# A change to a kernel

A Trainium2 kernel in Tile for eight cores. Each change is traced through the code before it is run; then its result is given, and at the end why.

## The inputs

The reference program's inputs, by name, type and shape, before any split over the cores:

~~~text
x: bfloat16 [2708, 512]
adj: bfloat16 [2708, 2708]
L1_gnn_Wks: bfloat16 [8, 512, 64]
L1_gnn_Wqs: bfloat16 [8, 512, 64]
L1_gnn_Wvs: bfloat16 [8, 512, 64]
L1_gnn_Wo: bfloat16 [8, 64, 512]
L2_gnn_W1: bfloat16 [512, 512]
L2_gnn_b1: bfloat16 [512]
L2_gnn_W3: bfloat16 [512, 512]
L2_gnn_b3: bfloat16 [512]
L2_gnn_Wf: bfloat16 [512, 512]
L2_gnn_bf: bfloat16 [512]
L3_gnn_W: bfloat16 [512, 512]
L3_gnn_b: bfloat16 [512]
~~~

## The kernel

This version passes the check below.

~~~python
from concourse import mybir
import concourse.bass as bass
from concourse.masks import make_identity
A = mybir.ActivationFunctionType
O = mybir.AluOpType
X = mybir.AxisListType
BF = mybir.dt.bfloat16
F32 = mybir.dt.float32
N = 2708
D = 512
T3 = 3
R = 339
NC = 8
P = 115
QO = (0, 112, 224)
QW = (112, 112, 115)
NB = 22
TB = ((0, 7), (7, 14), (14, 22))
CP = 352
NE = 5
W2 = NC * CP
RP = 340
GRP = [list(range(8))]
ET = mybir.EngineType
SUM_MIN, SUM_MAX = 1e-30, 1e30
SYNC = mybir.DependencyInfo(mybir.DependencyClass.Sync, mybir.DependencyReason.DATA)
def input_shard_spec():
    return {}
def kernel(tc, ins, outs):
    with tc.sbuf_pool(name="sb", bufs=1) as sb, tc.psum_pool(name="ps", bufs=2) as pp:
        with tc.manual_schedule(engines={ET.PE, ET.Activation, ET.DVE, ET.Pool}):
            good, redo = body(tc, ins, outs, sb, pp)
        with tc.If(good < 128):
            redo()
def body(tc, ins, outs, sb, pp):
    nc = tc.nc
    out = outs[0]
    x, adj = ins["x"], ins["adj"]
    pid_s = nc.sync.partition_id()
    start_s = nc.sync.snap((pid_s >> 1) * 677 + (pid_s % 2) * 338).with_bounds(min_val=0, max_val=N - R)
    pid_v = nc.vector.partition_id()
    xo = sb.tile([P, T3, D], BF, name="xo")
    adjn = sb.tile([P, T3, W2], BF, name="adjn", tag="big")
    def cols(t):
        return slice(QO[t], QO[t] + QW[t])
    def zero_pads(flat):
        v = flat.rearrange("p (k c) -> p k c", c=2 * CP)
        nc.gpsimd.memset(v[:, :, R : CP + 1], 0.0)
        nc.gpsimd.memset(v[:, :, CP + R : 2 * CP], 0.0)
    def load_adj(dst, t):
        rows = adj[bass.ds(start_s + QO[t], P), :].rearrange("p (k c) -> p k c", k=4)
        dst = dst.rearrange("p (k c) -> p k c", k=4)
        return [
            nc.sync.dma_start(out=dst[:, :, 0:R], in_=rows[:, :, 0:R]),
            nc.sync.dma_start(out=dst[:, :, CP + 1 : CP + R], in_=rows[:, :, R : 2 * R - 1]),
        ]
    for t in range(T3):
        xr = x[bass.ds(start_s + QO[t], QW[t]), :]
        nc.sync.dma_start(out=xo[: QW[t], t, :], in_=xr)
    for t in range(T3):
        zero_pads(adjn[:, t, :])
    for t in range(2):
        load_adj(adjn[:, t, :], t)
    ones = sb.tile([128, 512], BF, name="ones")
    nc.vector.memset(ones[:], 1.0)
    ident = sb.tile([128, 128], BF, name="ident")
    make_identity(nc, ident[:])
    mhalf = sb.tile([P, 8], F32, name="mhalf")
    nc.vector.memset(mhalf[:], -0.5)
    act0 = sb.tile([P, 8], F32, name="act0")
    HW = 4 * P
    emall = sb.tile([128, NE, 2 * HW + 16], BF, name="em")
    em = [emall[:, i, :] for i in range(NE)]
    vx = [sb.tile([128, 4, 132], BF, name=f"vx{q}") for q in range(T3)]
    kT = sb.tile([128, T3, 4, 128], BF, name="kT")
    rec = sb.tile([P, T3, NC], F32, name="rec")
    rdeg0 = sb.tile([P, T3], F32, name="rdeg0")
    nc.gpsimd.memset(rec[:], 1.0)
    nc.gpsimd.memset(rdeg0[:], 1.0)
    for v in vx:
        nc.gpsimd.memset(v[:], 1.0)
    nc.gpsimd.memset(kT[:, 2], 0.0)
    nc.scalar.activation(act0[:], mhalf[:], A.Exp)
    def s_tile():
        return pp.tile([128, 2, 512], F32, name="s_ps", tag="s")
    def m_tile(k, shape=None, dt=F32):
        if k == "c":
            return c_tile(shape, dt)
        return pp.tile(shape or [128, 512], dt, name=f"m{k}_ps", tag=f"m{k}", bufs=1)
    def c_tile(shape=None, dt=F32):
        return pp.tile(shape or [128, 512], dt, name="c_ps", tag="c")
    warm = m_tile(0)
    def keep_warm(n, first=False):
        for i in range(n):
            nc.tensor.matmul(warm[:, 8:512], ones[:, 0:128], ones[:, 0:504], start=first and i == 0, stop=True, skip_group_check=True)
    keep_warm(14, True)
    h = [sb.tile([128, D], BF, name=f"h{q}") for q in range(T3)]
    nc.gpsimd.memset(h[2][96:128, :], 0.0)
    mv = sb.tile([P, T3, 2], F32, name="mv")
    rstd = sb.tile([P, T3, 2], F32, name="rstd")
    def ln_stats(src, t, shift=True):
        w = QW[t]
        st = sb.tile([P, 6], F32, name="st", tag="st", bufs=3)
        nc.vector.bn_stats(st[:w], src[:w, t, :])
        nc.vector.bn_aggr(mv[:w, t, :], st[:w])
        nc.vector.tensor_scalar(mv[:w, t, 1:2], mv[:w, t, 1:2], 1e-5, None, O.add)
        nc.gpsimd.tensor_tensor(rstd[:w, t, 0:1], mv[:w, t, 1:2], mhalf[:w, 0:1], O.pow)
        if shift:
            nc.gpsimd.tensor_scalar(rstd[:w, t, 1:2], mv[:w, t, 0:1], rstd[:w, t, 0:1], -1.0, O.mult, O.mult)
    def ln_dve(src, t):
        w = QW[t]
        nc.vector.tensor_scalar(h[t][:w], src[:w, t, :], mv[:w, t, 0:1], rstd[:w, t, 0:1], O.subtract, O.mult)
    def ln_act(src, t):
        w = QW[t]
        return nc.scalar.activation(h[t][:w], src[:w, t, :], A.Relu, bias=rstd[:w, t, 1:2], scale=rstd[:w, t, 0:1])
    def send(cc, k, dst, src, repeat="R p f -> S p R f"):
        inc = cc.remote_dma_broadcast_einops(dst, src, remote_sem=cc.sems[k], repeat=repeat)
        cc.wait_inc(cc.sems[k], inc, acquire=[dst])
    ROWS = "R b i f -> S (R i) b f"
    def nrows(q):
        return 16 * (TB[q][1] - TB[q][0])
    def send_rows(cc, q, dst, halves=(2,)):
        b0, b1 = TB[q]
        cuts = (b0, b0 + 4, b1) if q in halves else (b0, b1)
        for i in range(len(cuts) - 1):
            rows = h[q][16 * (cuts[i] - b0) : 16 * (cuts[i + 1] - b0), :]
            send(cc, q + i, dst[:, cuts[i] : cuts[i + 1], :], rows.rearrange_multi_partition("(b i) f -> b i f", i=16), ROWS)
    g1 = sb.tile([128, NB, D], BF, name="g1")
    g2 = sb.tile([128, NC * T3 * 528], BF, name="g2")
    vall = g2[:, 0 : NB * 528].rearrange("p (b c) -> p b c", b=NB)
    g2y = vall[:, :, 0:D]
    g2o = g2[:].rearrange("p (r t f) -> p r t f", r=NC, t=T3)
    maskn = sb.tile([128, T3, W2], BF, name="maskn")
    incT = sb.tile([128, NB, RP], BF, name="incT")
    adjT = sb.tile([128, NB, RP], BF, name="adjT")
    cnt = sb.tile([P, T3], F32, name="cnt")
    sv = sb.tile([P, T3], F32, name="sv")
    dsv = sb.tile([P, T3, P], BF, name="dsv")
    def count(t):
        nc.vector.tensor_scalar(maskn[:P, t, :], adjp[:, t, :], 0.0, 0.0, O.is_gt, O.add, accum_out=cnt[:, t : t + 1])
        nc.gpsimd.tensor_scalar(sv[:, t : t + 1], cnt[:, t : t + 1], 1e-24, None, O.max)
        nc.gpsimd.tensor_tensor(sv[:, t : t + 1], sv[:, t : t + 1], mhalf[:, 0:1], O.pow)
    def diag_s(t):
        nc.vector.tensor_scalar(dsv[:, t, :], ident[:P, :P], sv[:, t : t + 1], None, O.mult)
    adjp = sb.tile([P, T3, W2], BF, name="adjp", tag="late")
    def perm(t):
        nc.vector.tensor_copy(adjp[:, t, :].rearrange("p (b r i) -> p b r i", b=NB, r=NC), adjn[:, t, :].rearrange("p (r b i) -> p b r i", b=NB, r=NC))
    def key_block(rows, b):
        return rows[:, 128 * b : 128 * b + 128]
    slots = {}
    def tr_evict(k, dstT, eng):
        q, g = k // 3, k % 3
        tl = slots[k]
        cp = nc.scalar.copy if eng == "A" else nc.vector.tensor_copy
        w = QW[q]
        if g < 2:
            d = dstT[:, 8 * g : 8 * g + 8, cols(q)].rearrange("p (a b) c -> p a b c", a=2)
            cp(d, tl[:, :, 0 : 4 * w].rearrange("p a (b c) -> p a b c", b=4))
        else:
            for a, n in ((0, 4), (1, 2)):
                b0 = 8 * g + 4 * a
                cp(dstT[:, b0 : b0 + n, cols(q)], tl[a][:, 0 : n * w].rearrange("p (b c) -> p b c", b=n))
    def tr_mm(k, with_mask):
        q, g = k // 3, k % 3
        tl = slots[k]
        w = QW[q]
        for i in range(8 if g < 2 else 6):
            bank = tl[:, i // 4, :] if g < 2 else tl[i // 4]
            o = bank[:, (i % 4) * w : (i % 4 + 1) * w]
            if with_mask:
                nc.tensor.matmul(o, key_block(maskn[:w, q, :], 8 * g + i), dsv[:w, q, :w], start=False, stop=True, skip_group_check=True)
            else:
                nc.tensor.matmul(o, key_block(adjp[:w, q, :], 8 * g + i), ident[:w, :w], start=(i % 4 == 0), stop=True, skip_group_check=True)
    def tr_adj(k, eng):
        slots[k] = s_tile() if k % 3 < 2 else [c_tile(), c_tile()]
        tr_mm(k, False)
        tr_evict(k, adjT, eng)
    def tr_inc(k, eng):
        tr_mm(k, True)
        tr_evict(k, incT, eng)
    x1 = sb.tile([P, T3, D], F32, name="x1")
    rs = sb.tile([P, T3], F32, name="rs")
    svb = sb.tile([P, T3], BF, name="svb")
    def row_sum(t):
        scratch = emall[:P].rearrange("p n c -> p (n c)")[:, 0:W2]
        nc.scalar.activation(scratch, adjp[:, t, :], A.Copy, accum_out=rs[:, t : t + 1])
    def row_degree(t):
        nc.gpsimd.tensor_scalar(svb[:, t : t + 1], sv[:, t : t + 1], 1.0, None, O.mult)
        nc.gpsimd.tensor_scalar(sv[:, t : t + 1], svb[:, t : t + 1], 1.0, None, O.mult)
        nc.gpsimd.tensor_scalar(rdeg0[:, t : t + 1], cnt[:, t : t + 1], sv[:, t : t + 1], rs[:, t : t + 1], O.mult, O.add)
    lasts = []
    with tc.collective(replica_groups=GRP, shared_outs=[g1[:]], sems=3) as cc:
        for t in range(T3):
            ln_stats(xo, t)
        for t in range(T3):
            lasts.append(ln_act(xo, t))
            send_rows(cc, t, g1, ())
        perm(0)
        count(0)
        tr_adj(0, "A")
        tr_adj(1, "A")
        keep_warm(4)
        perm(1)
        diag_s(0)
        tr_inc(0, "A")
        count(1)
        nc.gpsimd.memset(emall[:, :, 6 * P - 18 :], 0.0)
        tr_adj(2, "D")
        tr_inc(1, "A")
        row_sum(0)
        row_degree(0)
        tr_adj(3, "A")
        tr_inc(2, "D")
        diag_s(1)
    def wdma(out_, in_, after):
        d = nc.sync.dma_start(out=out_, in_=in_)
        tc.add_manual_dep(d.ins, after.ins.name, SYNC, reason="loads behind the gathers")
    def load_wh(name, ap):
        w = sb.tile([128, 4, NC, 64], BF, name=name)
        for c in range(4):
            wdma(w[:, c], ap.rearrange("h (p c) k -> c p h k", c=4)[c], last_h)
        return w
    last_h = lasts[-1]
    wk = load_wh("wk", ins["L1_gnn_Wks"])
    wv = sb.tile([128, NC, 4, 64], BF, name="wv")
    wdma(wv[:].rearrange("p h c k -> p h (c k)"), ins["L1_gnn_Wvs"].rearrange("h (p c) k -> p h (c k)", c=4), last_h)
    for d in load_adj(adjn[:, 2, :], 2):
        tc.add_manual_dep(d.ins, last_h.ins.name, SYNC, reason="loads behind the gathers")
    wq = load_wh("wq", ins["L1_gnn_Wqs"])
    def late_weights(after):
        bvec = sb.tile([128, 2, 4], BF, name="bvec")
        brow = sb.tile([1, 2, D], BF, name="brow")
        b13 = sb.tile([128, 2, 4], F32, name="b13")
        ws = []
        aps = (
            ("wo", ins["L1_gnn_Wo"].rearrange("h k f -> (h k) f")),
            ("w1", ins["L2_gnn_W1"]), ("w3", ins["L2_gnn_W3"]), ("wf", ins["L2_gnn_Wf"]), ("wl", ins["L3_gnn_W"]),
        )
        late = sb.tile([128, len(aps), 4, D], BF, name="late", tag="late")
        for i, (name, ap) in enumerate(aps):
            w = late[:, i]
            wdma(w, ap.rearrange("(c p) f -> p c f", p=128), after)
            ws.append(w)
            if i == 0:
                wdma(bvec[:, 0, :], ins["L2_gnn_b1"].rearrange("(c p) -> p c", p=128), after)
                wdma(bvec[:, 1, :], ins["L2_gnn_b3"].rearrange("(c p) -> p c", p=128), after)
                wdma(brow[:, 0, :], ins["L2_gnn_bf"].rearrange("(o f) -> o f", o=1), after)
                wdma(brow[:, 1, :], ins["L3_gnn_b"].rearrange("(o f) -> o f", o=1), after)
        return ws, bvec, brow, b13
    mrow = sb.tile([P, T3], F32, name="mrow")
    dm = sb.tile([P, T3, P], BF, name="dm")
    dz = sb.tile([128, RP], BF, name="dz")
    id16 = sb.tile([128, 16], BF, name="id16")
    mb = sb.tile([128, RP], BF, name="mb")
    zb = sb.tile([128, RP], BF, name="zb")
    f0_ = sb.tile([P, W2 // 2], BF, name="f0", tag="e0", bufs=1)
    f1 = sb.tile([P, T3, W2 // 4], BF, name="f1", tag="th", bufs=1)
    def tie_rows(t):
        hw = W2 // 4
        v = f1[:, t, :]
        f0 = maskn[:P, 2, 0 : W2 // 2] if t == 2 else f0_[:]
        nc.vector.tensor_tensor(f0[:], adjp[:, t, 0 : W2 // 2], adjp[:, t, W2 // 2 :], O.max)
        yield
        nc.vector.tensor_tensor(v, f0[:, 0:hw], f0[:, hw:], O.max)
        yield
        nc.vector.tensor_tensor(v[:, 0:352], v[:, 0:352], v[:, 352:704], O.max)
        nc.vector.tensor_tensor(v[:, 0:176], v[:, 0:176], v[:, 176:352], O.max)
        yield
        nc.vector.tensor_reduce(mrow[:, t : t + 1], v[:, 0:176], X.X, O.max)
        nc.vector.tensor_scalar(mrow[:, t : t + 1], mrow[:, t : t + 1], 1.0, None, O.max)
        nc.vector.tensor_scalar(dm[:, t, :], ident[:P, :P], mrow[:, t : t + 1], None, O.mult)
    def tie_id():
        nc.vector.tensor_copy(id16[:], ident[:, bass.ds(nc.vector.snap(pid_v * 16), 16)])
    def tie_bcast(ts, k):
        pm = m_tile(k)
        for t in ts:
            nc.tensor.matmul(pm[:, cols(t)], ones[: QW[t], 0:128], dm[: QW[t], t, : QW[t]], start=(t == ts[0]), stop=True, skip_group_check=True)
        c = slice(QO[ts[0]], QO[ts[-1]] + QW[ts[-1]])
        nc.vector.tensor_copy(mb[:, c], pm[:, c])
        nc.vector.tensor_scalar(zb[:, c], mb[:, c], 1.0, None, O.is_equal)
        c = slice(c.start, c.stop - c.stop % 16)
        v = [z[:, c].rearrange("p (b i) -> p b i", i=16) for z in (dz, zb)]
        nc.vector.tensor_tensor(v[0], v[1], id16[:].unsqueeze(1).to_broadcast([128, (c.stop - c.start) // 16, 16]), O.mult)
        if ts[-1] == 2:
            nc.vector.tensor_tensor(dz[:, 336:R], zb[:, 336:R], id16[:, 0:3], O.mult)
    flatm = maskn[:].rearrange("p t f -> p (t f)")
    tT = [flatm[:, NB * QO[q] : NB * (QO[q] + QW[q])].rearrange("p (b c) -> p b c", b=NB) for q in range(T3)]
    def tie_mask(q, t):
        w, (b0, b1) = QW[q], TB[t]
        nc.vector.tensor_tensor(
            tT[q][:, b0:b1], adjT[:, b0:b1, cols(q)], mb[:, cols(q)].unsqueeze(1).to_broadcast([128, b1 - b0, w]), O.is_equal
        )
        if t == q:
            base = NB * QO[q] + b0 * w
            blk = flatm[:, base : base + 7 * (w + 16)].rearrange("p (b c) -> p b c", b=7)[:, :, 0:16]
            nc.vector.tensor_tensor(blk, blk, dz[:, QO[q] : QO[q] + 112].rearrange("p (b i) -> p b i", i=16), O.max)
            if q == 2:
                blk = tT[q][:, NB - 1, 112:115]
                nc.vector.tensor_tensor(blk, blk, dz[:, 336:R], O.max)
    qT = sb.tile([128, T3, 4, P], BF, name="qT")
    kall = sb.tile([128, T3, 4, NC * 128], BF, name="kall", tag="big")
    def rows_T(src, w, k, relu=False):
        pt = m_tile(k, [128, 4, 256], BF)
        hT = sb.tile([128, 4, P], BF, name="hT", tag="hT", bufs=2)
        for c in range(4):
            part = src[:, c::4] if relu else src[:, c * 128 : (c + 1) * 128]
            nc.tensor.matmul(pt[:, c, 0:w], part, ident[:w, :w], is_transpose=True, start=True, stop=True)
        if relu:
            nc.vector.tensor_scalar(hT[:, :, 0:w], pt[:, :, 0:w], 0.0, None, O.max)
        else:
            nc.vector.tensor_copy(hT[:, :, 0:w], pt[:, :, 0:w])
        return hT[:, :, 0:w]
    def l0_part(ps, q, a, b):
        for i in range(a, b):
            nc.tensor.matmul(ps[: QW[q], :], incT[:, i, cols(q)], g1[:, i, :], start=(i == 0), stop=(i == NB - 1))
    x1_keep = nc.dram_tensor("x1_keep", [P, T3, D], F32).ap()
    def l0_fin(ps, q):
        w = QW[q]
        nc.vector.reciprocal(rdeg0[:w, q : q + 1], rdeg0[:w, q : q + 1])
        nc.vector.scalar_tensor_tensor(x1[:w, q, :], ps[:w, :], rdeg0[:w, q : q + 1], xo[:w, q, :], O.mult, O.add)
        nc.sync.dma_start(out=x1_keep[:w, q, :], in_=x1[:w, q, :])
        ln_stats(x1, q, False)
    def proj_T(w, hT, k, done, cuts=(1,)):
        pk = m_tile(k)
        n = hT.shape[2]
        for j in range(4):
            for c in range(4):
                nc.tensor.matmul(
                    pk[:, j * n : (j + 1) * n], w[:, c, 2 * j : 2 * j + 2, :].rearrange("p h k -> p (h k)"), hT[:, c, :],
                    start=(c == 0 and j == 0), stop=(c == 3), skip_group_check=True,
                )
            if j in cuts:
                yield
        done(pk[:, 0 : 4 * n].rearrange("p (j q) -> p j q", j=4))
        yield
    def project(cc, q, ks, with_z=True, q_first=False):
        w = QW[q]
        hT = rows_T(h[q][:w], w, ks[0], True)
        yield
        def k_done(pk):
            n = nrows(q)
            kv = kT[:, q, :, 0:n].rearrange("p j (i b) -> p j b i", i=16)
            nc.vector.tensor_copy(kv[:, :, 0:7], pk[:, :, 0:112].rearrange("p j (b i) -> p j b i", b=7))
            if w > 112:
                nc.vector.tensor_copy(kv[:, :, 7, 0 : w - 112], pk[:, :, 112:w])
            send(cc, 2 * q, kall[:, q, :, 0 : NC * n].rearrange("p j (r c) -> p j r c", r=NC), kT[:, q, :, 0:n], "R p j f -> S p j R f")
        def q_done(pq):
            if not with_z:
                nc.vector.tensor_copy(qT[:, q, :, 0:w], pq)
                return
            nc.vector.tensor_tensor(qT[:, q, :, 0:w], pq, zb[:, cols(q)].unsqueeze(1).to_broadcast([128, 4, w]), O.mult)
        queries = proj_T(wq, hT, ks[3], q_done, (0, 1, 2) if q else (1,))
        yield from proj_T(wk, hT, ks[1], k_done)
        if q_first:
            yield from queries
        pv = m_tile(ks[2])
        for c in range(4):
            nc.tensor.matmul(pv[:w, :], hT[:, c, :], wv[:, :, c, :], start=(c == 0), stop=(c == 3))
            if c == 1:
                yield
        (nc.vector.tensor_copy if q else nc.scalar.copy)(
            vx[q][:w, :, 0:130].rearrange("p j (h k) -> p j h k", h=2)[:, :, :, 0:64],
            pv[:w, :].rearrange("p (j h k) -> p j h k", j=4, h=2),
        )
        send(cc, 2 * q + 1, vall[:, TB[q][0] : TB[q][1], :], vx[q][: nrows(q)].rearrange("p j c -> p (j c)").rearrange_multi_partition("(b i) f -> b i f", i=16), ROWS)
        yield
        if not q_first:
            yield from queries
    def run(g, n):
        for _ in range(n):
            next(g)
    SEGS = ((0, (0,)), (1, (0, 1, 2)), (0, (1, 2)), (2, (0, 1, 2)))
    units = [(q, t, j, hf, g) for g, (q, ts) in enumerate(SEGS) for t in ts for j in range(4) for hf in range(2)]
    sps, accs = {}, {}
    def unit(u):
        q, t, j, hf, _ = units[u]
        b0, b1 = TB[t]
        return q, t, j, range(b0 + 4 * hf, min(b0 + 4 * hf + 4, b1)), QW[q]
    def qk(u):
        if u >= len(units):
            return
        q, t, j, blocks, w = unit(u)
        sp = sps[u] = s_tile()
        for i, b in enumerate(blocks):
            b0, b1 = TB[t]
            nb = b1 - b0
            for hh in range(2):
                nc.tensor.matmul(
                    sp[:, hh, i * w : (i + 1) * w],
                    kall[hh * 64 : hh * 64 + 64, t, j, b - b0 : b - b0 + 127 * nb + 1 : nb], qT[hh * 64 : hh * 64 + 64, q, j, 0:w],
                    start=(i == 0), stop=True, skip_group_check=True,
                )
    def soft(u):
        q, t, j, blocks, w = unit(u)
        n = len(blocks) * w
        e = sb.tile([128, 2 * HW], BF, name="e", tag="e", bufs=4)
        ev = e[:, 0 : 2 * n].rearrange("p (a b) -> p a b", a=2)
        m = em[u % NE]
        a = nc.scalar.activation(ev, sps.pop(u)[:, :, 0:n], A.Exp, scale=0.125)
        mask = tT[q][:, blocks[0] : blocks[-1] + 1, :].rearrange("p r c -> p (r c)").unsqueeze(1).to_broadcast([128, 2, n])
        nc.vector.tensor_tensor(m[:, 0 : 2 * n].rearrange("p (a b) -> p a b", a=2), ev, mask, O.mult)
        return a
    def av(u):
        q, t, j, blocks, w = unit(u)
        g = units[u][4]
        if g not in accs:
            accs[g] = [c_tile(), c_tile()]
        first, last = TB[SEGS[g][1][0]][0], TB[SEGS[g][1][-1]][1] - 1
        for hh in range(2):
            a = accs[g][(2 * j + hh) // 4]
            col = ((2 * j + hh) % 4) * 65
            for i, b in enumerate(blocks):
                c0 = (hh * len(blocks) + i) * w
                nc.tensor.matmul(
                    a[:, col : col + 65], em[u % NE][:, c0 : c0 + 128], vall[:, b, j * 132 + hh * 65 : j * 132 + hh * 65 + 65],
                    start=(col == 0 and b == first), stop=(b == last), skip_group_check=True,
                )
    spill = sb.tile([P, NC, 65], F32, name="spill", tag="e0", bufs=1)
    def put_aside(g):
        w = QW[SEGS[g][0]]
        for i in range(2):
            nc.vector.tensor_copy(spill[:w, 4 * i : 4 * i + 4].rearrange("p h k -> p (h k)"), accs[g][i][:w, 0:260])
    def attn_out(cc, q, acc, on_act, aside=False):
        w = QW[q]
        oq = sb.tile([P, NC, 64], BF, name="oq", tag="oq", bufs=1)
        vs = [acc[i][:w, 0:260].rearrange("p (h k) -> p h k", h=4) for i in range(2)]
        if aside:
            for i in range(2):
                sp = spill[:w, 4 * i : 4 * i + 4]
                nc.vector.tensor_tensor(sp, sp, vs[i], O.add)
                vs[i] = sp
            yield
        for i, v in enumerate(vs):
            r = rec[:w, q, 4 * i : 4 * i + 4]
            nc.vector.reciprocal(r, v[:, :, 64])
            nc.vector.tensor_tensor(oq[:w, 4 * i : 4 * i + 4], v[:, :, 0:64], r.unsqueeze(2).to_broadcast([w, 4, 64]), O.mult)
            if aside:
                yield
        spread = 0 if on_act else 1
        yield
        for _ in range(spread):
            yield
        oT = rows_T(oq[:w].rearrange("p h k -> p (h k)"), w, 0)
        yield
        for _ in range(spread):
            yield
        po = m_tile(1)
        for j in range(4):
            nc.tensor.matmul(po[:w, :], oT[:, j, :], wo[:, j, :], start=(j == 0), stop=(j == 3))
            if j == 1 and spread:
                yield
        for _ in range(spread):
            yield
        nc.vector.tensor_tensor(x1[:w, q, :], po[:w, :], x1[:w, q, :], O.add)
        for _ in range(2 * spread):
            yield
        ln_stats(x1, q)
        for _ in range(2 * spread):
            yield
        if on_act:
            ln_act(x1, q)
        else:
            hp = sb.tile([P, D], BF, name="hp", tag="oq", bufs=1)
            nc.gpsimd.tensor_scalar(hp[:w], x1[:w, q, :], rstd[:w, q, 0:1], rstd[:w, q, 1:2], O.mult, O.add)
            nc.gpsimd.tensor_scalar(h[q][:w], hp[:w], 0.0, None, O.max)
        if cc is not None:
            send_rows(cc, q, g1)
    def step(u):
        a = soft(u)
        qk(u + 2)
        if u > 1:
            av(u - 2)
        return a
    ORDER = [(0, 0), (1, 0), (2, 0), (0, 1), (0, 2), (1, 1), (1, 2), (2, 1), (2, 2)]
    HEAD = 4
    class Agg:
        def __init__(self, gsrc, aT, live, order=ORDER, head=HEAD):
            self.gsrc, self.aT, self.live = gsrc, aT, live
            two, one = s_tile(), s_tile()
            self.acc = [b[:, 0 : 4 * w].rearrange("p (f c) -> p f c", f=4) for b, w in zip((two[:, 0, :], one[:, 0, :], two[:, 1, :]), QW)]
            self.tail = order[head:]
            self.blocks(order[:head], None)
        def rest(self, chain, pre=()):
            self.live = list(pre)
            self.blocks(self.tail, chain)
            return self.live
        def blocks(self, order, chain):
            for q, t in order:
                for half in range(2):
                    b0, b1 = TB[t]
                    for b in range(b0, b0 + 4) if half == 0 else range(b0 + 4, b1):
                        for f in range(4):
                            nc.tensor.matmul(
                                self.acc[q][:, f, :], self.gsrc[:, b, f * 128 : (f + 1) * 128], self.aT[:, b, cols(q)],
                                start=(f == 0 and b == 0), stop=(b == NB - 1), skip_group_check=True,
                            )
                    for g in self.live:
                        next(g, None)
                if t == 2:
                    self.live.append(chain(q, self.acc[q]))
                    next(self.live[-1])
            if chain is None:
                drain(self.live)
    def drain(live):
        for _ in range(12):
            for g in live:
                next(g, None)
    acc0 = m_tile(1)
    tr_adj(4, "A")
    l0_part(acc0, 0, 0, 7)
    drain([tie_rows(0)])
    tie_id()
    tr_adj(5, "D")
    l0_part(acc0, 0, 7, 14)
    drain([tie_rows(1)])
    l0_part(acc0, 0, 14, 22)
    tr_inc(3, "A")
    tr_inc(4, "A")
    tr_inc(5, "A")
    row_sum(1)
    l0_fin(acc0, 0)
    acc1 = m_tile(0)
    l0_part(acc1, 1, 0, 11)
    ln_dve(x1, 0)
    row_degree(1)
    masks = {4: (1, 0), 13: (1, 1), 19: (1, 2), 29: (0, 1), 31: (0, 2), 42: (2, 0), 45: (2, 1), 55: (2, 2)}
    with tc.collective(replica_groups=GRP, shared_outs=[kall[:], g2[:]], sems=6) as cc:
        pr0 = project(cc, 0, (1, 1, 1, 1))
        run(pr0, 1)
        perm(2)
        l0_part(acc1, 1, 11, 13)
        run(pr0, 2)
        tr_adj(6, "A")
        count(2)
        l0_part(acc1, 1, 13, 14)
        run(pr0, 2)
        tr_adj(7, "A")
        row_sum(2)
        tie_bcast((0, 1), "c")
        l0_part(acc1, 1, 14, 17)
        run(pr0, 2)
        diag_s(2)
        tie_mask(0, 0)
        tr_adj(8, "D")
        l0_part(acc1, 1, 17, 20)
        tr_inc(6, "A")
        tr_inc(7, "A")
        l0_part(acc1, 1, 20, 22)
        qk(0)
        qk(1)
        l0_fin(acc1, 1)
        tr_mm(8, True)
        acc2 = m_tile(1)
        l0_part(acc2, 2, 0, 3)
        pr1 = project(cc, 1, (0, 0, 0, 0), q_first=True)
        pr2 = project(cc, 2, (0, 1, 0, 1))
        ties = tie_rows(2)
        done = 3
        for u in range(17):
            step(u)
            if u == 0:
                ln_dve(x1, 1)
            if u == 1:
                tr_evict(8, incT, "A")
            if u in masks:
                tie_mask(*masks[u])
            if u in (1, 2, 3, 4):
                run(pr1, (1, 2, 4, 2)[u - 1])
            n = {0: 3, 2: 2, 3: 2, 4: 4, 5: 4, 6: 4}.get(u, 0)
            l0_part(acc2, 2, done, done + n)
            done += n
            if u == 2:
                row_degree(2)
            if u == 7:
                l0_fin(acc2, 2)
            if u == 9:
                put_aside(0)
            if u == 10:
                ln_dve(x1, 2)
            if u >= 12:
                run(pr2, 1)
    with tc.collective(replica_groups=GRP, shared_outs=[g1[:]], sems=4) as cc:
        hooks = []
        for u in range(17, len(units)):
            a = step(u)
            if u in (20, 21, 22, 23):
                next(ties, None)
            if u == 26:
                tie_bcast((2,), 0)
            if u == 24:
                (wo, w1, w3, wf, wl), bvec, brow, b13 = late_weights(a)
            if u in (27, 28, 29, 30):
                run(pr2, 1)
            if u == 33:
                hooks.append(attn_out(cc, 1, accs[1], False))
            if u == 49:
                hooks.append(attn_out(cc, 0, accs[2], False, True))
            for g in hooks:
                next(g, None)
            if u in masks:
                tie_mask(*masks[u])
            if u == 40:
                nc.vector.tensor_copy(b13[:], bvec[:])
        av(len(units) - 2)
        av(len(units) - 1)
        last = attn_out(cc, 2, accs[3], True)
        next(last)
        ag = Agg(g1, adjT, [last])
    def ev4(tgt, bias=None):
        g = sb.tile([128, 4, P], BF, name="gT", tag="gT", bufs=2)
        g = g[:, :, 0 : tgt.shape[2]]
        if bias is None:
            nc.vector.tensor_copy(g[:, 0:2, :], tgt[:, 0:2, :])
            nc.scalar.copy(g[:, 2:4, :], tgt[:, 2:4, :])
            return g
        for f in range(4):
            if f % 2:
                nc.scalar.activation(g[:, f, :], tgt[:, f, :], A.Relu, bias=b13[:, bias, f : f + 1])
            else:
                nc.vector.tensor_scalar(g[:, f, :], tgt[:, f, :], b13[:, bias, f : f + 1], 0.0, O.add, O.max)
        return g
    def rows_mm(g, w, k, extra=()):
        py = m_tile(k)
        n, m = w.shape[2], g.shape[2]
        for c in range(4):
            nc.tensor.matmul(py[:m, 0:n], g[:, c, :], w[:, c, :], start=(c == 0), stop=(c == 3 and not extra))
        for i, (l, r) in enumerate(extra):
            nc.tensor.matmul(py[:m, 0:n], l[:, :m], r, start=False, stop=(i == len(extra) - 1))
        return py[:m, 0:n]
    ccol = sb.tile([128, NB + 1], F32, name="ccol")
    call = sb.tile([128, NC, NB + 1], F32, name="call")
    safe = sb.tile([P, 2, T3 * NC], F32, name="safe")
    safeb = sb.tile([128, 1], BF, name="safeb")
    nsafe = sb.tile([1, 1], mybir.dt.int32, name="nsafe")
    csum = sb.tile([128, NB], F32, name="csum")
    sel = sb.tile([128, 8, 16], F32, name="sel")
    blk8 = sb.tile([128, 8], F32, name="blk8")
    cown = sb.tile([P, NB], F32, name="cown")
    rdeg = sb.tile([P, T3], F32, name="rdeg")
    flg = sb.tile([128, 2], F32, name="flg")
    dup = sb.tile([128, 1], F32, name="dup")
    bb = sb.tile([P, D], BF, name="bb")
    cdr = sb.tile([P, T3], F32, name="cdr")
    nc.gpsimd.memset(flg[:, 0:1], 0.0)
    nc.gpsimd.memset(flg[:, 1:2], -1.0)
    nc.gpsimd.memset(rdeg[:], 1.0)
    nc.gpsimd.memset(ccol[:, NB : NB + 1], 1.0)
    def mask_step(i):
        for m in range(3 * i, min(3 * i + 3, NB)):
            nc.vector.tensor_scalar(incT[:, m, 0:R], adjT[:, m, 0:R], 0.0, 0.0, O.not_equal, O.add, accum_out=ccol[:, m : m + 1])
    rsum = flatm[:, 0 : 11 * R]
    def degrees():
        for i in range(8):
            mask_step(i)
            yield
        nc.vector.tensor_copy(dup[:], flg[:, bass.ds(nc.vector.snap(pid_v % 2), 1)])
        nc.vector.scalar_tensor_tensor(ccol[:, 0:NB], incT[:, :, 0], dup[:], ccol[:, 0:NB], O.mult, O.add)
        flat = rec[:].rearrange("p q h -> p (q h)")
        nc.vector.tensor_scalar(safe[:, 0, :], flat, SUM_MIN, None, O.is_ge)
        nc.vector.tensor_scalar(safe[:, 1, :], flat, SUM_MAX, None, O.is_le)
        nc.vector.tensor_reduce(ccol[:P, NB : NB + 1], safe[:].rearrange("p a b -> p (a b)"), X.X, O.min)
        t1 = rsum[:].rearrange("p (m c) -> p m c", m=11)
        for i, (a, b) in enumerate(((0, 3), (3, 6), (6, 9), (9, 11))):
            nc.vector.tensor_tensor(t1[:, a:b], incT[:, a:b, 0:R], incT[:, 11 + a : 11 + b, 0:R], O.add)
            if i % 2:
                yield
        nc.vector.tensor_tensor(t1[:, 0:5], t1[:, 0:5], t1[:, 5:10], O.add)
        nc.vector.tensor_tensor(t1[:, 0], t1[:, 0], t1[:, 10], O.add)
        yield
        nc.vector.tensor_tensor(t1[:, 0:2], t1[:, 0:2], t1[:, 2:4], O.add)
        nc.vector.tensor_tensor(t1[:, 0], t1[:, 0], t1[:, 1], O.add)
        nc.vector.tensor_tensor(t1[:, 0], t1[:, 0], t1[:, 4], O.add)
        yield
        nc.vector.tensor_copy(sel[:], id16[:].unsqueeze(1).to_broadcast([128, 8, 16]))
        nc.vector.tensor_reduce(blk8[:], ident[:].rearrange("p (b i) -> p b i", i=16), X.X, O.add)
        yield
    def phase1(ag, pre=()):
        with tc.collective(replica_groups=GRP, shared_outs=[g2[:]], sems=4) as cc:
            def conv1(q, tgt):
                g = ev4(tgt)
                w = QW[q]
                yield
                ph = c_tile()
                for f in range(4):
                    for c in range(4):
                        nc.tensor.matmul(ph[:, f * w : (f + 1) * w], w1[:, c, f * 128 : (f + 1) * 128], g[:, c, :], start=(c == 0 and f == 0), stop=(c == 3), skip_group_check=True)
                hr = ev4(ph[:, 0 : 4 * w].rearrange("p (f c) -> p f c", f=4), 0)
                yield
                py = rows_mm(hr, w3, q % 2)
                nc.scalar.copy(h[q][:w], py)
                send_rows(cc, q, g2y)
            return Agg(g2y, adjT, ag.rest(conv1, pre))
    def scales():
        own = sb.tile([P, 1], F32, name="own")
        pr = c_tile()
        nc.tensor.matmul(pr[:P, :], ones[0:1, :P], brow[:, 1, :], start=True, stop=True)
        nc.vector.tensor_copy(bb[:], pr[:P, :])
        yield
        pr = c_tile()
        for q in range(T3):
            nc.tensor.matmul(pr[:P, q : q + 1], rsum[:, QO[q] : QO[q] + P], ones[:, 0:1], start=(q == 0), stop=True, skip_group_check=True)
        yield
        nc.vector.tensor_reduce(csum[:], call[:, :, 0:NB].rearrange("p r m -> p m r"), X.X, O.add)
        nc.vector.tensor_reduce(safeb[:], call[:, :, NB], X.X, O.min)
        yield
        pc = m_tile(0)
        nc.tensor.matmul(pc[:P, 0:NB], sel[:].rearrange("p b i -> p (b i)")[:, :P], csum[:], start=True, stop=True)
        yield
        nc.vector.memset(own[:], 0.0)
        nc.vector.tensor_scalar(own[0:1, :], dup[0:1, :], -1.0, None, O.mult)
        for q in range(T3):
            b0, b1 = TB[q]
            nc.vector.tensor_tensor(cown[:, b0:b1], pc[:P, b0:b1], blk8[:P, 0 : b1 - b0], O.mult)
        for q in range(T3):
            w = QW[q]
            nc.vector.tensor_reduce(rdeg[:w, q : q + 1], cown[:w, TB[q][0] : TB[q][1]], X.X, O.add)
        yield
        nc.vector.tensor_tensor(rdeg[:, 0:1], rdeg[:, 0:1], own[:], O.add)
        nc.vector.reciprocal(rdeg[:], rdeg[:])
        nc.vector.tensor_tensor(cdr[:], pr[:P, 0:T3], rdeg[:], O.mult)
        yield
        pn = m_tile(0)
        nc.tensor.matmul(pn[0:1, 0:1], safeb[:], ones[:, 0:1], start=True, stop=True)
        yield
        nc.vector.tensor_copy(nsafe[:], pn[0:1, 0:1])
    ag = phase1(ag, [degrees()])
    def phase2(ag, first):
        outs_ = [g1[:], call[:]] if first else [g1[:]]
        with tc.collective(replica_groups=GRP, shared_outs=outs_, sems=5 if first else 4) as cc:
            def conv2(q, tgt):
                g = ev4(tgt, 1)
                yield
                py = rows_mm(g, wf, q % 2, [(ones[0:1, :], brow[:, 0, :])])
                w = QW[q]
                th = sb.tile([P, D], F32, name="th", tag="th", bufs=1)
                nc.scalar.activation(th[:w], py, A.Tanh)
                nc.vector.tensor_tensor(x1[:w, q, :], x1[:w, q, :], th[:w], O.add)
                ln_stats(x1, q)
                yield
                yield
                yield
                yield
                ln_act(x1, q)
                send_rows(cc, q, g1)
            if first:
                send(cc, 4, call[:], ccol[:])
            return Agg(g1, incT, ag.rest(conv2) + ([scales()] if first else []), ORDER, 4)
    ag = phase2(ag, True)
    ov = out[:, :].rearrange("(k c) f -> c k f", k=4)
    def add_bias():
        for q in range(T3):
            w = QW[q]
            nc.vector.scalar_tensor_tensor(x1[:w, q, :], bb[:w], cdr[:w, q : q + 1], x1[:w, q, :], O.mult, O.add)
            yield
    def phase3(ag, pre):
        with tc.collective(replica_groups=GRP, shared_outs=[g2[:]], sems=6) as cc:
            def final(q, tgt):
                g = ev4(tgt)
                yield
                w = QW[q]
                for hf in range(2):
                    c = slice(hf * 256, hf * 256 + 256)
                    k = 2 * q + hf
                    py = rows_mm(g, wl[:, :, c], k % 2)
                    nc.vector.scalar_tensor_tensor(h[q][:w, c], py, rdeg[:w, q : q + 1], x1[:w, q, c], O.mult, O.add)
                    send(cc, k, g2o[:w, :, q, c], h[q][:w, c])
                    r0 = QO[q]
                    nc.sync.dma_start(out=ov[r0 : r0 + w, :, c], in_=g2o[:w, 0:8:2, q, c])
                    lo = 1 if q == 0 else 0
                    (nc.scalar if q == 2 else nc.sync).dma_start(out=ov[338 + r0 + lo : 338 + r0 + w, :, c], in_=g2o[lo:w, 1:8:2, q, c])
            drain(ag.rest(final, [pre]))
    phase3(ag, add_bias())
    good = nc.values_load(nsafe[0:1, 0:1], min_val=0, max_val=128)
    def redo():
        for q in range(T3):
            nc.sync.dma_start(out=x1[: QW[q], q, :], in_=x1_keep[: QW[q], q, :])
        with tc.collective(replica_groups=GRP, shared_outs=[kall[:], g2[:]], sems=6) as cc:
            for q in range(T3):
                ln_stats(x1, q)
                ln_act(x1, q)
                for _ in project(cc, q, (0, 1, 0, 1), with_z=False):
                    pass
        adq, ex = maskn[:P, 0, :], maskn[:P, 1, :]
        scr = g1[:P].rearrange("p b f -> p (b f)").bitcast(F32)
        bias, sc = scr[:, 0:W2], scr[:, W2 : 2 * W2]
        mx = sb.tile([P, 2], F32, name="mx")
        for q in range(T3):
            w = QW[q]
            exT = maskn[:, 2, 0 : NB * w].rearrange("p (b c) -> p b c", b=NB)
            zero_pads(adq)
            load_adj(adq, q)
            blk = adq[:w, bass.ds(nc.vector.snap(pid_v * CP + QO[q]), w)]
            nc.vector.tensor_tensor(blk, blk, ident[:w, :w], O.max)
            nc.vector.tensor_scalar(bias, adq, -1.0, 1e16, O.add, O.mult)
            accs[q] = [c_tile(), c_tile()]
            for hd in range(NC):
                j, hh = hd // 2, hd % 2
                for t in range(T3):
                    sp = s_tile()
                    n = nrows(t)
                    for a in range(2):
                        nc.tensor.matmul(
                            sp[:w, a, 0 : 4 * n], qT[hh * 64 : hh * 64 + 64, q, j, 0:w],
                            kall[hh * 64 : hh * 64 + 64, t, j, 4 * a * n : 4 * (a + 1) * n], start=True, stop=True,
                        )
                    for a in range(2):
                        for r in range(4):
                            c0 = (4 * a + r) * CP + QO[t]
                            v = [z[:w, c0 : c0 + n].rearrange("p (b i) -> p b i", i=16) for z in (sc, bias)]
                            s = sp[:w, a, r * n : (r + 1) * n].rearrange("p (i b) -> p b i", i=16)
                            nc.vector.scalar_tensor_tensor(v[0], s, 0.125, v[1], O.mult, O.add)
                nc.vector.tensor_reduce(mx[:w, 0:1], sc[:w], X.X, O.max)
                nc.vector.tensor_scalar(mx[:w, 1:2], mx[:w, 0:1], -1.0, None, O.mult)
                nc.scalar.activation(
                    ex[:w].rearrange("p (b r i) -> p r b i", b=NB, r=NC), sc[:w].rearrange("p (r b i) -> p r b i", b=NB, r=NC), A.Exp, bias=mx[:w, 1:2]
                )
                for g in range(3):
                    pt = m_tile(g % 2, [128, 8, 128], BF)
                    nb = min(8, NB - 8 * g)
                    for i in range(nb):
                        nc.tensor.matmul(pt[:, i, 0:w], key_block(ex[:w], 8 * g + i), ident[:w, :w], is_transpose=True, start=True, stop=True)
                    nc.vector.tensor_copy(exT[:, 8 * g : 8 * g + nb, :], pt[:, 0:nb, 0:w])
                col = (hd % 4) * 65
                for b in range(NB):
                    nc.tensor.matmul(
                        accs[q][hd // 4][:w, col : col + 65], exT[:, b, :], vall[:, b, j * 132 + hh * 65 : j * 132 + hh * 65 + 65],
                        start=(hd % 4 == 0 and b == 0), stop=(b == NB - 1), skip_group_check=True,
                    )
            for _ in attn_out(None, q, accs[q], True):
                pass
        with tc.collective(replica_groups=GRP, shared_outs=[g1[:]], sems=3) as cc:
            for q in range(T3):
                send_rows(cc, q, g1, ())
        ag = phase1(Agg(g1, adjT, []))
        ag = phase2(ag, False)
        phase3(ag, add_bias())
    return good, redo
~~~

## The check

Each version is built for the chip and then run in the instruction-level simulator with its race detector on. The run must end, and the outputs must be finite and agree with the reference within bounds. A version can fail by a data race, a semaphore race, a deadlock, NaN or inf, wrong values, a read of memory that it has not written, or a refusal by the build. The simulator fills memory that was never written with NaN and refuses most reads of bytes that still belong to an earlier tile. Tile gives a tile its slot at its first write; tiles of one tag take their slots in the order in which the code first writes them, while other ready work may be reordered; a deadlock over slots is found when the kernel is built.

## Change 1, to the kernel above

~~~diff
--- before.py
+++ after.py
@@ -471,8 +471,9 @@
         if u > 1:
             av(u - 2)
         return a
-    ORDER = [(0, 0), (1, 0), (2, 0), (0, 1), (0, 2), (1, 1), (1, 2), (2, 1), (2, 2)]
-    HEAD = 4
+    ORDER = [(q, t) for t in range(T3) for q in range(T3)]
+    STAGGERED = [(0, 0), (1, 0), (2, 0), (0, 1), (0, 2), (1, 1), (1, 2), (2, 1), (2, 2)]
+    HEAD = 6
     class Agg:
         def __init__(self, gsrc, aT, live, order=ORDER, head=HEAD):
             self.gsrc, self.aT, self.live = gsrc, aT, live
@@ -689,7 +690,7 @@
                 py = rows_mm(hr, w3, q % 2)
                 nc.scalar.copy(h[q][:w], py)
                 send_rows(cc, q, g2y)
-            return Agg(g2y, adjT, ag.rest(conv1, pre))
+            return Agg(g2y, adjT, ag.rest(conv1, pre), STAGGERED, 4)
     def scales():
         own = sb.tile([P, 1], F32, name="own")
         pr = c_tile()
@@ -744,7 +745,7 @@
                 send_rows(cc, q, g1)
             if first:
                 send(cc, 4, call[:], ccol[:])
-            return Agg(g1, incT, ag.rest(conv2) + ([scales()] if first else []), ORDER, 4)
+            return Agg(g1, incT, ag.rest(conv2) + ([scales()] if first else []))
     ag = phase2(ag, True)
     ov = out[:, :].rearrange("(k c) f -> c k f", k=4)
     def add_bias():
~~~

### Trace

1. Hunks.
 - Hunk 1: `ORDER` becomes t-major: (0,0),(1,0),(2,0),(0,1),(1,1),(2,1),(0,2),(1,2),(2,2). The old list becomes `STAGGERED`, and `HEAD` goes from 4 to 6. It touches the two `s` tiles of every Agg by default (`order=ORDER, head=HEAD`).
 - Hunk 2: phase1's returned Agg (g2y, adjT) takes `STAGGERED, 4`, which is what it had before.
 - Hunk 3: phase2's returned Agg (g1, incT) drops `ORDER, 4` for the new defaults. No tile, shape, semaphore or tag is added.

2. Names. The default arguments are evaluated when `class Agg` is executed, after `ORDER` and `HEAD` are bound in `body`. `STAGGERED` is bound there too, before phase1 is called. `self.blocks(order[:head], None)` would call `None` if a head held t == 2. The six heads have t in {0,1}, and STAGGERED's first four are (0,0),(1,0),(2,0),(0,1), so no call to `None` occurs.

3. Do the sums still start and stop correctly? For each q, the t sequence is 0,1,2 in both lists. `start=(f == 0 and b == 0)` fires on block 0 and `stop=(b == NB - 1)` on block 21. The three accumulators are `two[:,0]`, `one[:,0]` and `two[:,1]`, separate banks of 512 fp32. The Trainium skill's PSUM page says a starting matmul clears only the bits of its own bank, so interleaving the three q does not disturb them. The additions per element even keep their old order.

4. First Agg, head (1,1),(2,1) now inside the second collective: is g1[:,7:14] sent by then? There are 9 × 8 = 72 units. `attn_out(cc, 1, ...)` enters at u=33 and `attn_out(cc, 0, ..., True)` at u=49. The latter has 1 + 2 yields for `aside`, then about ten more, ending near u=62, below 72. Both sends precede the Agg in trace order, with `wait_inc(..., acquire=[dst])`. The old head already read t=1 through (0,1). `last` stands at its first yield; (0,0) half 0 gives oT, and half 1 gives po, `ln_act` and the q=2 send. The t=2 reads remain in the tail.

5. Phase1 tail, now (0,2),(1,2),(2,2): are conv1's sends recorded before g2y is read? After (0,2), conv1(0) has next 1. The halves of (1,2) give next 2 (`hr`) and next 3 (`send_rows`). conv1(1) then gets next 1, and (2,2) gives 2 and 3. conv1(2) gets next 1. So sends 0 and 1 precede the g2y head at (0,0) and (0,1). conv1(2) sends at (0,0) half 1, and t=2 is read later, in phase2. The margin shrank but the order is intact.

6. `degrees()` loses four steps in that tail. It has 13 yields; it receives 6 there, 8 in the new Agg's head and up to 12 from `drain(self.live)`. It ends before phase2, so `send(cc, 4, call[:], ccol[:])` and the incT Agg see finished values.

7. Phase2's tail is the staggered one as before. conv2(0): next 1 after (0,2), 2–3 in (1,1), 4–5 in (1,2), next 6 with its send in (2,1) half 0. conv2(1) reaches 5 in (2,2), and sends after (0,0) half 0 of the new head. conv2(2) starts after (2,2), and sends at (2,0) half 0. The t=1 reads at (0,1),(1,1),(2,1) follow send 1. Could PE, in program order, wait for something behind it? Send 1's own matmuls were issued at next 2, and its later work is DVE, Pool and ACT. No cycle follows.

8. `scales()` gets 12 steps instead of 8 before the drain; it needs 8. Its `m_tile(0)` comes at step 4, after conv2(2)'s m0 tile at step 1, as before. `cdr`, `rdeg` and `bb` are written before phase3.

9. Phase3 tail (0,2),(1,2),(2,2): `add_bias` covers q=0 and q=1 in (0,2), and q=2 in (1,2) half 0, ahead of `final(0)`'s second step in the live list. final(1) ends in (2,2), and final(2) in the outer drain. Sends use k = 2q + hf, 0 to 5, with `sems=6`.

10. Slots: tags `s`, `gT`, `m0`, `m1`, `c`. Each chain's `ev4` reads its accumulator at next 1, before the next Agg's first write. In phase1 each g/hr pair is consumed before the next g is written, so two `gT` slots suffice. Redo builds `Agg(g1, adjT, [])` with the same bounds.

11. Weighing: no fault emerges. The riskiest new access is the t=1 reads of g1 in the six-block head of phase2's Agg, closed by conv2(1)'s `send_rows(cc, q, g1)` being recorded after (0,0) half 0. The forecast is a pass.

Verdict before the run: it passes the check (chance of passing: 92 in 100).

### Result

The version passed the check.

## Why change 1 passed

A near version failed with a data race:

~~~text
concourse.bass_interp.WorkerRaceCondition: Worker process crashed during simulation: 1 (exit code 1), 3 (exit code 1), 4 (exit code 1), 5 (exit code 1), 6 (exit code 1), 7 (exit code 1), 8 (exit code 1)
Worker 1 raised bass_rust.RaceCondition: Multi-core race on g1_166: prior op issued by core 0, current op issued by core 1 (detected on core 0)
WRITE(g1_166) without proper synchronization with prior op READ(g1_166) which is core 0 PE instruction #4035, but this WRITE is only synchronized with core 0 PE instructions through #3542.
[cut]
~~~

From that version to this one:

~~~diff
--- before.py
+++ after.py
@@ -473,4 +473,5 @@
         return a
     ORDER = [(q, t) for t in range(T3) for q in range(T3)]
+    STAGGERED = [(0, 0), (1, 0), (2, 0), (0, 1), (0, 2), (1, 1), (1, 2), (2, 1), (2, 2)]
     HEAD = 6
     class Agg:
@@ -690,5 +691,5 @@
                 nc.scalar.copy(h[q][:w], py)
                 send_rows(cc, q, g2y)
-            return Agg(g2y, adjT, ag.rest(conv1, pre))
+            return Agg(g2y, adjT, ag.rest(conv1, pre), STAGGERED, 4)
     def scales():
         own = sb.tile([P, 1], F32, name="own")
~~~

The place that the near version breaks is the g1 hand-over in phase2, and the line that holds it is `return Agg(g2y, adjT, ag.rest(conv1, pre), STAGGERED, 4)`. That Agg's tail runs inside phase2 and clocks conv2, which has five yields, so `send_rows(cc, q, g1)` is reached at its sixth `next`.

With STAGGERED the tail is (0,2),(1,1),(1,2),(2,1),(2,2). conv2(0) takes next 1 after (0,2) and next 6 in (2,1) half 0, so its send is recorded before the new Agg reads g1.

In the near version the tail is (0,2),(1,2),(2,2). Next 5 falls in (2,2) half 1, and next 6 in (0,0) half 0 of the new Agg, after that half's matmuls have already read `g1[:, 0:4]`. By the settled rule, this `wait_inc` executes nothing and does not hold accesses of `acquire=[dst]` that are traced before it, so those reads wait for no count.

The message fits: core 1's WRITE of g1_166 is unordered with core 0's PE READ #4035, being synchronized only through #3542. That #4035 is one of these matmuls is likely; the message does not name the line. The kernel before the change had the same staggered tail, as its default `ORDER`.

The trace in hindsight. One step has a false detail: step 4 puts the first Agg inside the second collective, but `ag = Agg(g1, adjT, [last])` stands in the third, the second one whose `shared_outs` is g1; its counts and its conclusion do not depend on that. Step 7 carries the pass: its count of conv2(0), ending "next 6 with its send in (2,1) half 0", recounts correctly, as do the placements of conv2(1) and conv2(2). It did not say that the unchanged `STAGGERED, 4` is what keeps send 0 ahead of the t=0 reads. Step 11 chose the t=1 reads instead: five half-steps separate send 1 from (0,1), while only three separate send 0 from (0,0). The reasons are therefore right but miss the tighter place in that hand-over. The smallest margin to a t=0 read is in step 5, where two half-steps separate conv1(0)'s send from the g2y read at (0,0). The run settles the slot doubt of step 10 and the ordering doubts of steps 5 and 9 for the simulator; chip behaviour is not run.

To carry over. When a block order also clocks generators that send, count each generator's `next` calls up to its send, and check, for every row group, that its send is recorded before the following Agg's first read of that row group in the buffer.
